# Group-norm statistics moved from VectorE to ScalarE accumulator outputs, with rescheduled side-bank uses and output stores issued from the ScalarE queue

A Trainium2 kernel in raw Bass, reviewed for correctness before it was run.

## The reference

~~~python
import numpy as np
import jax
import jax.numpy as jnp
def _softmax(x, axis=-1):
    return jax.nn.softmax(x, axis=axis)
def _gelu(x):
    return jax.nn.gelu(x, approximate=True)
def _silu(x):
    return jax.nn.silu(x)
def _sigmoid(x):
    return jax.nn.sigmoid(x)
def _layernorm(x, axis=-1, eps=1e-05):
    m = jnp.mean(x, axis=axis, keepdims=True)
    v = jnp.var(x, axis=axis, keepdims=True)
    return (x - m) / jnp.sqrt(v + eps)
def _scatter_add(tgt, idx, src, axis=0):
    return tgt.at[idx].add(src)
def _segment_sum(src, seg, n):
    return jax.ops.segment_sum(src, seg, n)
kernel_name = 'mk_conv_preact_d2_conv_nhwc384_r4_81de7d'
def setup_inputs(seed: int=0):
    np.random.seed(seed)
    _w = jnp.asarray
    def _rec_inputs():
        import jax
        import jax.numpy as jnp
        _gk = jax.random.key(seed)
        x = -0.0001476 + 0.9999 * jax.random.normal(jax.random.fold_in(_gk, 1), (32, 56, 56, 96), jnp.float32)
        return x
    x = _rec_inputs()
    def _L0_conv_setup():
        import jax, jax.numpy as jnp
        import numpy as np
        B, H, W, C = (32, 56, 56, 96)
        HEADS, K, PAD, STRIDE = (12, 3, 1, 2)
        KK = K * K
        key = jax.random.key(seed)
        ks = jax.random.split(key, 5)
        x = jax.random.normal(ks[0], (B, H, W, C), jnp.float32)
        W_v = jax.random.normal(ks[1], (C, C), jnp.float32) / np.float32(np.sqrt(C))
        W_a = jax.random.normal(ks[2], (C, KK * KK * HEADS), jnp.float32) / np.float32(np.sqrt(C))
        b_a = jnp.zeros((KK * KK * HEADS,), jnp.float32)
        W_o = jax.random.normal(ks[3], (C, C), jnp.float32) / np.float32(np.sqrt(C))
        b_o = jnp.zeros((C,), jnp.float32)
        return {'x': x, 'W_v': W_v, 'W_a': W_a, 'b_a': b_a, 'W_o': W_o, 'b_o': b_o}
    _L0_conv_all = _L0_conv_setup()
    _L0_conv_in = {k: v for k, v in _L0_conv_all.items() if k in ('W_v', 'W_a', 'b_a', 'W_o', 'b_o')}
    del _L0_conv_all
    def _L1_conv_setup():
        import jax, jax.numpy as jnp
        import numpy as np
        from jax import lax
        key = jax.random.key(seed)
        k1, k2 = jax.random.split(key)
        x = jax.random.normal(k1, (16, 28, 28, 96), dtype=jnp.float32)
        w = jax.random.normal(k2, (3, 3, 96, 1), dtype=jnp.float32)
        return {'x': x, 'w': w}
    _L1_conv_all = _L1_conv_setup()
    _L1_conv_in = {k: v for k, v in _L1_conv_all.items() if k in ('w',)}
    del _L1_conv_all
    return {'x': x, 'L0_conv_W_v': _L0_conv_in['W_v'], 'L0_conv_W_a': _L0_conv_in['W_a'], 'L0_conv_b_a': _L0_conv_in['b_a'], 'L0_conv_W_o': _L0_conv_in['W_o'], 'L0_conv_b_o': _L0_conv_in['b_o'], 'L1_conv_w': _L1_conv_in['w']}
def reference(x, L0_conv_W_v, L0_conv_W_a, L0_conv_b_a, L0_conv_W_o, L0_conv_b_o, L1_conv_w):
    import jax
    import jax.numpy as jnp
    def _L0_conv_ref(x, W_v, W_a, b_a, W_o, b_o):
        import jax, jax.numpy as jnp
        import numpy as np
        B, H, W, C = (32, 56, 56, 96)
        HEADS, K, PAD, STRIDE = (12, 3, 1, 2)
        KK = K * K
        b, hh, ww, c = x.shape
        hd = c // HEADS
        h, w = (-(-hh // STRIDE), -(-ww // STRIDE))
        scale = hd ** (-0.5)
        ii = (jnp.arange(h) * STRIDE)[:, None] + jnp.arange(K)
        jj = (jnp.arange(w) * STRIDE)[:, None] + jnp.arange(K)
        v = x @ W_v
        v_pad = jnp.pad(v, ((0, 0), (PAD, PAD), (PAD, PAD), (0, 0)))
        v_patch = v_pad[:, ii[:, :, None, None], jj[None, None, :, :], :]
        v_un = v_patch.transpose(0, 1, 3, 2, 4, 5).reshape(b, h * w, KK, HEADS, hd).transpose(0, 3, 1, 2, 4)
        x_pool = x.reshape(b, h, STRIDE, w, STRIDE, c).mean(axis=(2, 4))
        a = x_pool @ W_a + b_a
        a = a.reshape(b, h * w, HEADS, KK, KK).transpose(0, 2, 1, 3, 4)
        a = jax.nn.softmax(a * scale, axis=-1)
        out = jnp.einsum('bnpqk,bnpkd->bnpqd', a, v_un)
        out = out.transpose(0, 2, 3, 1, 4).reshape(b, h, w, K, K, c).transpose(0, 1, 3, 2, 4, 5)
        folded = jnp.zeros((b, hh + 2 * PAD, ww + 2 * PAD, c), x.dtype)
        folded = folded.at[:, ii[:, :, None, None], jj[None, None, :, :], :].add(out)
        y = folded[:, PAD:PAD + hh, PAD:PAD + ww, :]
        return y @ W_o + b_o
    def _L1_conv_ref(x, w):
        import jax, jax.numpy as jnp
        import numpy as np
        from jax import lax
        kh, kw, C, mult = w.shape
        w_clip = jnp.clip(w, -1.0, 1.0)
        binary_kernel = w_clip + lax.stop_gradient(jnp.sign(w_clip) - w_clip)
        k = binary_kernel.reshape(kh, kw, 1, C * mult)
        out = lax.conv_general_dilated(x, k, window_strides=(1, 1), padding='SAME', rhs_dilation=(1, 1), dimension_numbers=('NHWC', 'HWIO', 'NHWC'), feature_group_count=C)
        return out
    def _gn(v, G=32, eps=1e-05):
        B_, H_, W_, C_ = v.shape
        g = v.reshape(B_, H_, W_, G, C_ // G)
        m = jnp.mean(g, axis=(1, 2, 4), keepdims=True)
        s = jnp.var(g, axis=(1, 2, 4), keepdims=True)
        return ((g - m) / jnp.sqrt(s + eps)).reshape(v.shape)
    def _ln_c(v, eps=1e-06):
        m = jnp.mean(v, axis=-1, keepdims=True)
        s = jnp.var(v, axis=-1, keepdims=True)
        return (v - m) / jnp.sqrt(s + eps)
    def _ln_t(v, eps=1e-05):
        m = jnp.mean(v, axis=-1, keepdims=True)
        s = jnp.var(v, axis=-1, keepdims=True)
        return (v - m) / jnp.sqrt(s + eps)
    def _to_tokens(v):
        B_, H_, W_, C_ = v.shape
        return v.reshape(B_, H_ * W_, C_)
    def _from_tokens(t, like):
        return t.reshape(like.shape)
    x = x + _L0_conv_ref(_gn(x), L0_conv_W_v, L0_conv_W_a, L0_conv_b_a, L0_conv_W_o, L0_conv_b_o)
    x = x + _L1_conv_ref(_gn(x), L1_conv_w)
    return x
_drawn_inputs = setup_inputs
def setup_inputs(seed=0):
    import zlib
    import numpy as np
    out = dict(_drawn_inputs(seed))
    spreads = {'L0_conv_b_a': (0.0, 0.58), 'L0_conv_b_o': (0.0, 0.1)}
    factors = {}
    for name, (base, spread) in spreads.items():
        noise = np.random.default_rng([zlib.crc32(name.encode()), seed]).standard_normal(out[name].shape)
        drawn = base * np.exp(spread * noise) if base else spread * noise
        out[name] = jnp.asarray(drawn.astype(out[name].dtype))
    for name, factor in factors.items():
        out[name] = (out[name] * factor).astype(out[name].dtype)
    return out
~~~

## The kernel before

This version passed the check below.

~~~python
import concourse.bass as bass
from concourse import mybir
from contextlib import ExitStack
BATCH, SIDE, CH = 32, 56, 96
HEADS, DIM, TAPS = 12, 8, 3
GROUP = 3
WIN = SIDE // 2
GRID = WIN + 1
PIX = SIDE * SIDE
PAD_P = SIDE + 2
PAD_V = SIDE + 3
TP, TT = 112, PIX // 112
HALF = WIN // 2
UNIT = HALF * WIN
ROWS = (HALF + 1, HALF)
PIX0 = (0, SIDE // 2 - 1)
PIXN = (SIDE // 2 + 2, SIDE // 2 + 1)
V_ROWS = 2 * (HALF - 1) + 5
KK = TAPS * TAPS
QN = KK * HEADS
PN = TAPS * HEADS
CHUNK = 448
SCALE = float(DIM) ** -0.5
AXIS = {
    0: [(0, [(0, 1, 0)]), (1, [(0, 1, 1)]), (2, [(0, 1, 2)])],
    1: [(0, [(0, 2, 0)]), (1, [(0, 2, 1)]), (2, [(0, 2, 2), (1, 0, 0)]), (3, [(1, 0, 1)]), (4, [(1, 0, 2)])],
}
CLASSES = [(1, 1), (1, 0), (0, 1), (0, 0)]
TERMS = [(c, rv, cv, [(r, cols[0], TAPS if len(cols) == 2 else cols[0][1]) for r in rows])
         for c, (pr, pc) in enumerate(CLASSES) for rv, rows in AXIS[pr] for cv, cols in AXIS[pc]]
SLOTS = len(TERMS) // 2
NOT_PRE = (0, 4, 14, 24, 30, 31)
LAST = [max(n for n, t in enumerate(TERMS) if t[0] == c) // 2 for c in range(4)]
BODY = 2 * SLOTS
LAG = 3
PRODUCTS = 4
V_CUTS = ((0, 8, 16, 23, 30), (0, 8, 15, 22, 29))
PARTS = 2
STACKED = PARTS * (TAPS + 1) * HEADS
SELS = TAPS + 1
PART_UP = 4096.0
PRE = [s for s in range(SLOTS) if TERMS[2 * s][0] == TERMS[2 * s + 1][0] and s not in NOT_PRE]
def both(t, *what):
    return [(t, 0, what[0], 0, *what[1:]), ((t + SLOTS) % BODY, (t + SLOTS) // BODY, what[0], 1, *what[1:])]
def in_order(pieces):
    return sorted(pieces, key=lambda p: p[0])
V, LOG, IN, OUT, GA, GB = "values", "logits", "in", "out", "mean", "var"
USES = in_order(
    [p for k in range(4) for p in both(SLOTS + k, V, k)]
    + [p for k in range(KK) for p in both(min(17 + k, 24), LOG, k)]
    + [(5 + k // 2, 0, IN, 0, k) for k in range(7)] + [(57 + k, 0, OUT, 0, k) for k in range(7)]
    + [(8, 0, GA, 1, 0), (10, 0, GB, 1, 0), (12, 0, GA, 0, 0), (13, 0, GB, 0, 0)])
assert len(USES) % 2 == 0
MAX, SUM, INV = "max", "sum", "invert"
SOFT = in_order([p for what, ats in ((MAX, (25, 26, 26, 27)), (SUM, (38, 39, 39, 40)), (INV, (40, 41)))
                 for n, at in enumerate(ats) for p in both(at, what, n)])
SUB, MUL, LOW = "subtract", "multiply", "low"
FINE = in_order([p for k in range(KK) for p in both(28 + k, SUB, k)] + [p for n, (what, k) in enumerate((
    (MUL, 0), (MUL, 1), (MUL, 2), (MUL, 3), (MUL, 4), (MUL, 5), (LOW, 0), (LOW, 1), (LOW, 2),
    (MUL, 6), (MUL, 7), (MUL, 8), (LOW, 3), (LOW, 4), (LOW, 5), (LOW, 6), (LOW, 7), (LOW, 8)))
    for p in both(43 + n * 17 // 18, what, k)])
EXP, UP, HIGH = "exponential", "scale up", "high"
SMOOTH = in_order([p for n in range(3) for p in both(31 + 3 * n, EXP, n)] + both(42, UP, 0)
                  + [p for n, at in enumerate((46, 49, 53)) for p in both(at, HIGH, n)])
NORMED, POOLED = (14, 44), (15, 45)
TAP_SLOTS = (list(range(13, 25)) + list(range(28, 38)) + list(range(42, 56)))
assert len(TAP_SLOTS) == 36 == 4 * KK
def pre_no(g):
    h, s = divmod(g, SLOTS)
    return h * len(PRE) + PRE.index(s) + 1
def done(pieces, home, *what):
    n = next(n for n, p in enumerate(pieces) if p[2:] == what)
    return upto(len(pieces), home + pieces[n][1], n + 1)
def upto(per_body, i, n):
    return (i + 1) * per_body + n
def build_program(nc, x, W_v, W_a, b_a, W_o, b_o, w_conv, ident, group, select, out):
    F32, F16 = mybir.dt.float32, mybir.dt.float16
    ALU, ACT, AX = mybir.AluOpType, mybir.ActivationFunctionType, mybir.AxisListType
    ctx = ExitStack()
    with ctx:
        def sb(name, shape, dt=F32):
            return ctx.enter_context(nc.sbuf_tensor(name, shape, dt))
        def sem(name):
            return ctx.enter_context(nc.semaphore(name))
        idn = sb("idn", [TP, TP])
        grp = sb("grp", [CH, CH])
        sel = sb("sel", [STACKED, SELS, CH], F16)
        wv = sb("wv", [CH, CH])
        wo = sb("wo", [CH, CH])
        wa = sb("wa", [CH, KK, KK, HEADS])
        ba = sb("ba", [QN, KK])
        bo = sb("bo", [CH, 1])
        wc = sb("wc", [CH, KK])
        sg = sb("sg", [CH, KK])
        sg2 = sb("sg2", [CH, KK])
        half_neg = sb("half_neg", [CH, 1])
        eps = sb("eps", [CH, 1])
        tok_in = sb("tok_in", [TP, TT, CH])
        tok_out = sb("tok_out", [TP, 2, 4, CH])
        X0 = sb("X0", [CH, PIX])
        XN = sb("XN", [CH, PIXN[0], SIDE])
        X1 = sb("X1", [CH, SIDE, SIDE])
        ACC = sb("ACC", [CH, SIDE, SIDE])
        XP = sb("XP", [CH, PAD_P, PAD_P])
        VAL = [sb(f"VAL{h}", [CH, V_ROWS, PAD_V]) for h in range(2)]
        pc = sb("pc", [CH, PIXN[0], WIN])
        pooled = sb("pooled", [CH, ROWS[0], WIN])
        att = [sb(f"att{h}", [QN, KK, ROWS[h] * WIN]) for h in range(2)]
        top = [sb(f"top{h}", [QN, ROWS[h] * WIN]) for h in range(2)]
        parts = [sb(f"part{p}", [QN, KK, ROWS[0], GRID], F16) for p in range(PARTS)]
        stack = [sb(f"stack{h}", [STACKED, TAPS, KK, HALF + 1, GRID], F16) for h in range(2)]
        prod = sb("prod", [CH, PRODUCTS, 2, UNIT])
        stats = sb("stats", [CH, 2, 7, 6])
        mv = sb("mv", [CH, 2, 2])
        nmean = sb("nmean", [CH, 2])
        dev = sb("dev", [CH, 2])
        dev2 = sb("dev2", [CH, 2])
        gvar = sb("gvar", [CH, 2])
        gve = sb("gve", [CH, 2])
        rstd = sb("rstd", [CH, 2])
        shift = sb("shift", [CH, 2])
        bc = [ctx.enter_context(nc.psum_tensor(f"bc{b}", [128, 2, 512], F32)) for b in range(2)]
        acc = [ctx.enter_context(nc.psum_tensor(f"acc{b}", [128, 512], F32)) for b in range(2)]
        side = [ctx.enter_context(nc.psum_tensor(f"side{b}", [128, 512], F32)) for b in range(2)]
        weights_in = sem("weights_in")
        weights_up = sem("weights_up")
        pads_zero = sem("pads_zero")
        bcast_full = sem("bcast_full")
        prod_ready = sem("prod_ready")
        summed = sem("summed")
        y_added = sem("y_added")
        side_full = sem("side_full")
        side_read = sem("side_read")
        xn_ready = sem("xn_ready")
        pool_step = sem("pool_step")
        soft_step = sem("soft_step")
        fine_step = sem("fine_step")
        smooth_step = sem("smooth_step")
        pre_added = sem("pre_added")
        stacked = [sem(f"stacked{h}") for h in range(2)]
        gn_chunk = sem("gn_chunk")
        gn_stat = sem("gn_stat")
        gn_dev = sem("gn_dev")
        gn_scale = sem("gn_scale")
        acc_init = sem("acc_init")
        x1_init = sem("x1_init")
        xp_ready = sem("xp_ready")
        tapped = sem("tapped")
        x_in = sem("x_in")
        y_out = [sem(f"y_out{b}") for b in range(2)]
        N_W = 8 + KK
        N_PADS = 9
        RESTACK = 16 * 4 * PARTS * TAPS // 2
        x_v = x.rearrange("b h w c -> b (h w) c").rearrange("b (p t) c -> b p t c", t=TT)
        out_v = out.rearrange("b h w c -> b (h w) c").rearrange("b (p t) c -> b p t c", t=TT)
        X0t = X0[:, :].rearrange("c (p t) -> c t p", t=TT)
        ACCf = ACC[:, :, :].rearrange("c h w -> c (h w)")
        ACCt = ACCf.rearrange("c (p t) -> c t p", t=TT)
        X0i = X0[:, :].rearrange("c (h w) -> c h w", w=SIDE)
        wa_in = X1[:, :, :].rearrange("c h w -> c (h w)")[:, 0:KK * QN]
        def a4(h):
            return att[h][:, :, :].rearrange("r k (i j) -> r k i j", j=WIN)
        def use_on(use, s1, s2, cv):
            _, late, kind, which, _ = use
            if kind == OUT or (kind in (GA, GB) and which == 1):
                return cv
            return s2 if late else s1
        def store_no(i, k):
            return 16 * ((4 - k % 2) * (i - 1) + k // 2 + 1)
        def until(eng, sm, value):
            if not isinstance(value, int) or value > 0:
                eng.wait_ge(sm, value)
        def skip(eng, sm, n=1):
            eng.drain().then_inc(sm, n)
        def steps(eng, body):
            body(-1, True, False, False)
            body(0, True, True, False)
            with eng.Fori(1, BATCH - 1) as i:
                body(i, True, True, True)
            body(BATCH - 1, False, True, True)
            body(BATCH, False, False, True)
        block = ctx.enter_context(nc.Block())
        @block.sync
        def _(sp):
            for dst, src in ((idn[:, :], ident), (grp[:, :], group), (wv[:, :], W_v), (wo[:, :], W_o),
                             (bo[:, :], b_o.rearrange("(c o) -> c o", o=1)),
                             (wa_in, W_a)):
                sp.dma_start(dst, src).then_inc(weights_in, 16)
            sp.dma_start(tok_in[0:STACKED, 0:SELS, :], select).then_inc(weights_in, 16)
            ba_v = b_a.rearrange("(n q k) -> q n k", n=HEADS, q=KK)
            for q in range(KK):
                sp.dma_start(ba[q * HEADS:(q + 1) * HEADS, :], ba_v[q]).then_inc(weights_in, 16)
            sp.dma_start(wc[:, :], w_conv).then_inc(weights_in, 16)
            for b in range(2):
                sp.sem_inc(y_out[b], 16)
            sp.wait_ge(weights_up, 2)
            def restack(home, h):
                for p, (sm, pieces, last) in enumerate(((smooth_step, SMOOTH, (HIGH, h, 2)), (fine_step, FINE, (LOW, h, KK - 1)))):
                    until(sp, sm, done(pieces, home, *last))
                    for q in range(TAPS):
                        sp.dma_start(stack[h][p * PN:(p + 1) * PN, q, :, 0:ROWS[h], :],
                                     parts[p][q * PN:(q + 1) * PN, :, 0:ROWS[h], :]).then_inc(stacked[h], 16)
                        row = PARTS * PN + p * HEADS
                        n = ROWS[h] * GRID - 1
                        sp.dma_start(
                            stack[h][row:row + HEADS, q].rearrange("r (a b) i j -> r a b (i j)", b=TAPS)[:, :, 2, 0:n],
                            parts[p][q * PN:q * PN + HEADS].rearrange("r (a b) i j -> r a b (i j)", b=TAPS)[:, :, 0, 1:n + 1],
                        ).then_inc(stacked[h], 16)
            def body(i, s1, s2, cv):
                if s1:
                    until(sp, side_full, done(USES, i - 1, IN, 0, 6))
                    sp.dma_start(tok_in[:, :, :], x_v[i + 1]).then_inc(x_in, 16)
                if s2:
                    restack(i - 1, 1)
                if s1:
                    restack(i, 0)
                if cv:
                    for k in range(7):
                        until(sp, side_read, done(USES, i, OUT, 0, k))
                        sp.dma_start(out_v[i - 1, :, 4 * k:4 * k + 4, :], tok_out[:, k % 2, :, :]).then_inc(y_out[k % 2], 16)
            steps(sp, body)
            for b in range(2):
                sp.wait_ge(y_out[b], store_no(BATCH + 1, b))
        @block.gpsimd
        def _(pool):
            nc.gpsimd.memset(half_neg[:, :], -0.5).then_inc(pads_zero, 1)
            nc.gpsimd.memset(eps[:, :], 1e-5).then_inc(pads_zero, 1)
            nc.gpsimd.memset(XP[:, :, :], 0.0).then_inc(pads_zero, 1)
            for h in range(2):
                nc.gpsimd.memset(VAL[h][:, :, :], 0.0).then_inc(pads_zero, 1)
                nc.gpsimd.memset(stack[h][:, :, :, :, :], 0.0).then_inc(pads_zero, 1)
            for p in range(PARTS):
                nc.gpsimd.memset(parts[p][:, :, :, :], 0.0).then_inc(pads_zero, 1)
            pool.wait_ge(pads_zero, N_PADS)
            def pooling(i, h):
                n = 0 if h == 0 else 2
                until(pool, xn_ready, upto(2, i, h + 1))
                until(pool, pool_step, upto(4, i, n))
                r0 = 2 * (HALF if h else 0) - PIX0[h]
                nr = 2 * ROWS[h]
                xv = XN[:, r0:r0 + nr, :].rearrange("c r (w two) -> c r w two", two=2)
                nc.gpsimd.tensor_tensor(pc[:, 0:nr, :], xv[:, :, :, 0], xv[:, :, :, 1],
                                        ALU.add).then_inc(pool_step, 1)
                until(pool, pool_step, upto(4, i, n + 1))
                until(pool, side_full, done(USES, i if h else i - 1, LOG, 1 - h, KK - 1))
                pv = pc[:, 0:nr, :].rearrange("c (r two) w -> c r two w", two=2)
                nc.gpsimd.tensor_tensor(pooled[:, 0:ROWS[h], :], pv[:, :, 0, :], pv[:, :, 1, :],
                                        ALU.add).then_inc(pool_step, 1)
            def fine(home, what, h, k):
                if what == SUB:
                    if k == 0:
                        until(pool, soft_step, done(SOFT, home, MAX, h, 3))
                    nc.gpsimd.tensor_tensor(att[h][:, k, :], att[h][:, k, :], top[h][:, :],
                                            ALU.subtract).then_inc(fine_step, 1)
                elif what == MUL:
                    if k == 0:
                        until(pool, smooth_step, done(SMOOTH, home, UP, h, 0))
                    nc.gpsimd.tensor_tensor(att[h][:, k, :], att[h][:, k, :], top[h][:, :],
                                            ALU.mult).then_inc(fine_step, 1)
                else:
                    until(pool, smooth_step, done(SMOOTH, home, HIGH, h, k // 3))
                    nc.gpsimd.tensor_tensor(parts[1][:, k, 0:ROWS[h], 0:WIN], a4(h)[:, k], parts[0][:, k, 0:ROWS[h], 0:WIN],
                                            ALU.subtract).then_inc(fine_step, 1)
            def pre_add(i, g):
                until(pool, prod_ready, upto(BODY, i, g + 1))
                p = prod[:, g % PRODUCTS, :, :]
                nc.gpsimd.tensor_tensor(p[:, 0, :], p[:, 0, :], p[:, 1, :], ALU.add).then_inc(pre_added, 1)
            def norm_scale(i, g):
                n = 0 if g else 3
                c = slice(g, g + 1)
                until(pool, side_read, done(USES, i, GB, g, 0))
                nc.gpsimd.tensor_tensor(gve[:, c], eps[:, :], gvar[:, c], ALU.subtract).then_inc(gn_scale, 1)
                until(pool, gn_scale, upto(6, i, n + 1))
                nc.gpsimd.tensor_tensor(rstd[:, c], gve[:, c], half_neg[:, :], ALU.pow).then_inc(gn_scale, 1)
                until(pool, gn_scale, upto(6, i, n + 2))
                nc.gpsimd.tensor_tensor(shift[:, c], nmean[:, c], rstd[:, c], ALU.mult).then_inc(gn_scale, 1)
            def body(i, s1, s2, cv):
                for g in range(BODY):
                    h, s = divmod(g, SLOTS)
                    for at, late, *what in FINE:
                        if at == g:
                            if s2 if late else s1:
                                fine(i - late, *what)
                            else:
                                skip(pool, fine_step)
                    for at, do, sm, n, which in ((11, lambda: norm_scale(i, 1), gn_scale, 3, cv),
                                                 (14, lambda: norm_scale(i, 0), gn_scale, 3, s1),
                                                 (POOLED[0], lambda: pooling(i, 0), pool_step, 2, s1),
                                                 (POOLED[1], lambda: pooling(i, 1), pool_step, 2, s1)):
                        if at == g:
                            if which:
                                do()
                            else:
                                skip(pool, sm, n)
                    if s in PRE:
                        if s2:
                            pre_add(i, g)
                        elif s == PRE[0]:
                            skip(pool, pre_added, len(PRE))
            steps(pool, body)
        @block.scalar
        def _(act):
            act.wait_ge(weights_in, 16 * N_W)
            act.wait_ge(pads_zero, N_PADS)
            def read_use(i, n, late, kind, which, k):
                bank = side[n % 2]
                until(act, side_full, upto(len(USES), i, n + 1))
                if kind == V:
                    h = which
                    r0, r1 = V_CUTS[h][k], V_CUTS[h][k + 1]
                    if k == 0:
                        until(act, prod_ready, upto(BODY, i, 0 if h else SLOTS))
                    top_row = 1 - h
                    ins = nc.scalar.activation(
                        VAL[h][:, top_row + r0:top_row + r1, 1:1 + SIDE],
                        bank[0:CH, 0:(r1 - r0) * SIDE].rearrange("c (r w) -> c r w", w=SIDE), ACT.Identity)
                elif kind == LOG:
                    h, cols = which, ROWS[which] * WIN
                    until(act, fine_step, done(FINE, i - 1, LOW, h, k))
                    ins = nc.scalar.activation(att[h][:, k, :], bank[0:QN, 0:cols],
                                               ACT.Identity, bias=ba[:, k:k + 1])
                elif kind == IN:
                    if k == 0:
                        until(act, x1_init, upto(1, i, 1))
                    ins = nc.scalar.activation(X0t[:, 4 * k:4 * k + 4, :],
                                               bank[0:CH, 0:4 * TP].rearrange("c (t p) -> c t p", t=4), ACT.Identity)
                elif kind == OUT:
                    act.wait_ge(y_out[k % 2], store_no(i, k))
                    ins = nc.scalar.activation(tok_out[:, k % 2, :, :],
                                               bank[0:TP, 0:4 * CH].rearrange("p (t c) -> p t c", t=4), ACT.Identity)
                else:
                    g = which
                    ins = nc.scalar.activation((nmean if kind == GA else gvar)[:, g:g + 1], bank[0:CH, 0:1],
                                               ACT.Identity)
                ins.then_inc(side_read, 1)
            def smooth(home, what, h, n):
                if what == EXP:
                    a = att[h][:, 3 * n:3 * n + 3, :]
                    until(act, fine_step, done(FINE, home, SUB, h, 3 * n + 2))
                    ins = nc.scalar.activation(a, a, ACT.Exp, scale=SCALE)
                elif what == UP:
                    until(act, soft_step, done(SOFT, home, INV, h, 1))
                    ins = nc.scalar.activation(top[h][:, :], top[h][:, :], ACT.Identity, scale=PART_UP)
                else:
                    until(act, fine_step, done(FINE, home, MUL, h, 3 * n + 2))
                    if n == 0:
                        until(act, stacked[1 - h], RESTACK * (home + 1 + h))
                        until(act, bcast_full, upto(BODY, home, BODY if h else SLOTS))
                    ins = nc.scalar.activation(parts[0][:, 3 * n:3 * n + 3, 0:ROWS[h], 0:WIN], a4(h)[:, 3 * n:3 * n + 3],
                                               ACT.Identity)
                ins.then_inc(smooth_step, 1)
            def normed(i, h):
                if h == 0:
                    until(act, gn_scale, upto(6, i, 6))
                until(act, pool_step, upto(4, i, 2 * h))
                until(act, side_read, done(USES, i if h else i - 1, V, 1 - h, 3))
                rows = slice(PIX0[h], PIX0[h] + PIXN[h])
                nc.scalar.activation(XN[:, 0:PIXN[h], :], X0i[:, rows, :], ACT.Identity,
                                     bias=shift[:, 0:1], scale=rstd[:, 0:1]).then_inc(xn_ready, 1)
            def start_acc(i):
                until(act, y_added, upto(8, i, 0))
                nc.scalar.activation(ACC[:, :, :], X1[:, :, :], ACT.Identity).then_inc(acc_init, 1)
            def start_x1(i):
                until(act, acc_init, upto(1, i, 1))
                until(act, side_read, done(USES, i - 1, IN, 0, 6))
                nc.scalar.activation(X1[:, :, :], X0i, ACT.Identity, bias=bo[:, 0:1]).then_inc(x1_init, 1)
            def rimmed(i):
                until(act, gn_scale, upto(6, i, 3))
                nc.scalar.activation(XP[:, 1:1 + SIDE, 1:1 + SIDE], ACC[:, :, :], ACT.Identity,
                                     bias=shift[:, 1:2], scale=rstd[:, 1:2]).then_inc(xp_ready, 1)
            def body(i, s1, s2, cv):
                more = [(3, start_acc, (i,), acc_init, cv), (4, start_x1, (i,), x1_init, s2),
                        (12, rimmed, (i,), xp_ready, cv)]
                more += [(NORMED[h], normed, (i, h), xn_ready, s1) for h in range(2)]
                more += [(at, smooth, (i - late, *what), smooth_step, s2 if late else s1) for at, late, *what in SMOOTH]
                for g in range(BODY):
                    for n, use in enumerate(USES):
                        if use[0] == g:
                            if use_on(use, s1, s2, cv):
                                read_use(i, n, *use[1:])
                            else:
                                skip(act, side_read)
                    for at, do, what, sm, on in more:
                        if at == g:
                            if on:
                                do(*what)
                            else:
                                skip(act, sm)
            steps(act, body)
        @block.vector
        def _(dve):
            dve.wait_ge(weights_in, 16 * N_W)
            nc.vector.tensor_scalar(wa[:, :, :, :], wa_in.rearrange("c (n q k) -> c k q n", n=HEADS, q=KK),
                                    0.25, None, ALU.mult).then_inc(weights_up, 1)
            nc.vector.tensor_copy(sel[:, :, :], tok_in[0:STACKED, 0:SELS, :]).then_inc(weights_up, 1)
            nc.vector.tensor_scalar(wc[:, :], wc[:, :], -1.0, 1.0, ALU.max, ALU.min).then_inc(weights_up, 1)
            dve.wait_ge(weights_up, 3)
            nc.vector.tensor_scalar(sg[:, :], wc[:, :], 0.0, None, ALU.is_gt).then_inc(weights_up, 1)
            nc.vector.tensor_scalar(sg2[:, :], wc[:, :], 0.0, None, ALU.is_lt).then_inc(weights_up, 1)
            dve.wait_ge(weights_up, 5)
            nc.vector.tensor_tensor(sg[:, :], sg[:, :], sg2[:, :], ALU.subtract).then_inc(weights_up, 1)
            dve.wait_ge(weights_up, 6)
            nc.vector.tensor_tensor(sg[:, :], sg[:, :], wc[:, :], ALU.subtract).then_inc(weights_up, 1)
            dve.wait_ge(weights_up, 7)
            nc.vector.tensor_tensor(sg[:, :], sg[:, :], wc[:, :], ALU.add).then_inc(weights_up, 1)
            dve.wait_ge(weights_up, 8)
            dve.wait_ge(pads_zero, N_PADS)
            def product(i, g):
                h, s = divmod(g, SLOTS)
                if s == 0:
                    until(dve, side_read, done(USES, i - 1, V, h, 3))
                (_, r0, c0, _), (_, r1, c1, _) = TERMS[2 * s:2 * s + 2]
                v0 = VAL[h][:, r0:r0 + 2 * HALF - 1:2, c0:c0 + 2 * WIN - 1:2]
                v = bass.AP(v0.tensor, v0.offset, [v0.ap[0], [(r1 - r0) * PAD_V + c1 - c0, 2], *v0.ap[1:]])
                until(dve, bcast_full, upto(BODY, i, g + 1))
                until(dve, summed, upto(BODY, i, g + 1 - PRODUCTS))
                b = bc[g % 2][0:CH, :, 0:UNIT].rearrange("c a (i j) -> c a i j", j=WIN)
                nc.vector.tensor_tensor(prod[:, g % PRODUCTS, :, :].rearrange("c a (i j) -> c a i j", j=WIN),
                                        b, v, ALU.mult).then_inc(prod_ready, 1)
            def add_class(i, h, c):
                until(dve, summed, upto(BODY, i, h * SLOTS + LAST[c] + 1))
                if h == 0 and c == 0:
                    until(dve, x1_init, upto(1, i, 1))
                pr, pq = CLASSES[c]
                r0 = 2 * HALF * h + pr
                xv = X1[:, r0:r0 + 2 * HALF - 1:2, pq:pq + 2 * WIN - 1:2]
                nc.vector.tensor_tensor(xv, acc[c % 2][0:CH, 0:UNIT].rearrange("c (i j) -> c i j", j=WIN), xv,
                                        ALU.add).then_inc(y_added, 1)
            def soft(home, what, h, n):
                w = ROWS[h] * WIN
                c = slice(n * w // 4, (n + 1) * w // 4)
                by_window = att[h][:, :, :].rearrange("r k n -> r n k")
                if what == MAX:
                    if n == 0:
                        until(dve, side_read, done(USES, home, LOG, h, KK - 1))
                        until(dve, fine_step, done(FINE, home - 1, MUL, h, KK - 1))
                    ins = nc.vector.tensor_reduce(top[h][:, c], by_window[:, c, :], AX.X, ALU.max)
                elif what == SUM:
                    if n == 0:
                        until(dve, smooth_step, done(SMOOTH, home, EXP, h, 2))
                    ins = nc.vector.tensor_reduce(top[h][:, c], by_window[:, c, :], AX.X, ALU.add)
                else:
                    c = slice(n * w // 2, (n + 1) * w // 2)
                    until(dve, soft_step, done(SOFT, home, SUM, h, 2 * n + 1))
                    ins = nc.vector.reciprocal(top[h][:, c], top[h][:, c])
                ins.then_inc(soft_step, 1)
            def channel_stats(i, g, k):
                if g:
                    until(dve, acc_init, upto(1, i, 1))
                else:
                    until(dve, side_read, done(USES, i, IN, 0, 6))
                src = ACCf if g else X0[:, :]
                nc.vector.bn_stats(stats[:, g, k, :], src[:, CHUNK * k:CHUNK * (k + 1)]).then_inc(gn_chunk, 1)
            def channel_means(i, g):
                nc.vector.bn_aggr(mv[:, g, :], stats[:, g, :, :].rearrange("c a b -> c (a b)")).then_inc(gn_stat, 1)
            def group_dev(i, g):
                n = 0 if g else 2
                c = slice(g, g + 1)
                until(dve, side_read, done(USES, i, GA, g, 0))
                until(dve, gn_stat, upto(4, i, n + 1))
                nc.vector.tensor_tensor(dev[:, c], mv[:, g, 0:1], nmean[:, c], ALU.add).then_inc(gn_dev, 1)
                until(dve, gn_dev, upto(2, i, 1 if g else 2))
                nc.vector.scalar_tensor_tensor(dev2[:, c], dev[:, c], dev[:, c], mv[:, g, 1:2], ALU.mult,
                                               ALU.add).then_inc(gn_stat, 1)
            def tap(i, n):
                t, part = divmod(n, 4)
                ty, tx = divmod(t, TAPS)
                r0 = part * (SIDE // 4)
                if n == 0:
                    until(dve, xp_ready, upto(1, i, 1))
                until(dve, tapped, upto(36, i, n - 3))
                a = ACC[:, r0:r0 + SIDE // 4, :]
                nc.vector.scalar_tensor_tensor(a, XP[:, r0 + ty:r0 + ty + SIDE // 4, tx:tx + SIDE], sg[:, t:t + 1], a,
                                               ALU.mult, ALU.add).then_inc(tapped, 1)
            add_at = {min(LAST[c] + LAG + 1, SLOTS - 1): c for c in range(3)}
            def body(i, s1, s2, cv):
                plan = [(at, soft, (i - late, *what), soft_step, s2 if late else s1) for at, late, *what in SOFT]
                plan += [(4 + k // 3, channel_stats, (i, 1, k), gn_chunk, cv) for k in range(7)]
                plan += [(7, channel_means, (i, 1), gn_stat, cv), (9, group_dev, (i, 1), gn_stat, cv)]
                plan += [(9 + k // 4, channel_stats, (i, 0, k), gn_chunk, s1) for k in range(7)]
                plan += [(11, channel_means, (i, 0), gn_stat, s1), (12, group_dev, (i, 0), gn_stat, s1)]
                plan += [(at, tap, (i, n), tapped, cv) for n, at in enumerate(TAP_SLOTS)]
                for g in range(BODY):
                    h, s = divmod(g, SLOTS)
                    if g == 7 and cv:
                        until(dve, gn_chunk, upto(14, i, 7))
                    if g == 11 and s1:
                        until(dve, gn_chunk, upto(14, i, 14))
                    if s2:
                        product(i, g)
                    elif s == 0 and s1:
                        skip(dve, prod_ready, SLOTS)
                        skip(dve, y_added, 4)
                    if s2 and s in add_at:
                        add_class(i, h, add_at[s])
                    if s == 2 and (s2 if h else cv):
                        add_class(i if h else i - 1, 1 - h, 3)
                    for at, do, what, sm, on in plan:
                        if at == g:
                            if on:
                                do(*what)
                            else:
                                if do is group_dev:
                                    skip(dve, gn_dev)
                                skip(dve, sm)
            steps(dve, body)
        @block.tensor
        def _(pe):
            pe.wait_ge(weights_in, 16 * N_W)
            pe.wait_ge(weights_up, 2)
            pe.wait_ge(pads_zero, N_PADS)
            def fill_use(i, n, late, kind, which, k):
                bank = side[n % 2]
                until(pe, side_read, upto(len(USES), i, n - 1))
                if kind == V:
                    h = which
                    r0, r1 = V_CUTS[h][k], V_CUTS[h][k + 1]
                    if k == 0:
                        until(pe, xn_ready, upto(2, i - late, h + 1))
                    last = nc.tensor.matmul(bank[0:CH, 0:(r1 - r0) * SIDE], wv[:, :], XN[:, r0:r1, :],
                                            start=True, stop=True)
                elif kind == LOG:
                    h = which
                    if k == 0:
                        until(pe, pool_step, upto(4, i, 2 * h + 2))
                    last = nc.tensor.matmul(bank[0:QN, 0:ROWS[h] * WIN], wa[:, k, :, :],
                                            pooled[:, 0:ROWS[h], :], start=True, stop=True)
                elif kind == IN:
                    if k == 0:
                        until(pe, x_in, 16 * (i + 2))
                    for t in range(4):
                        last = nc.tensor.transpose(bank[0:CH, t * TP:(t + 1) * TP], tok_in[:, 4 * k + t, :], idn[:, :])
                elif kind == OUT:
                    if k == 0:
                        until(pe, tapped, upto(36, i, 36))
                    for t in range(4):
                        last = nc.tensor.transpose(bank[0:TP, t * CH:(t + 1) * CH], ACCt[:, 4 * k + t, :],
                                                   idn[0:CH, 0:CH])
                else:
                    g = which
                    until(pe, gn_stat, upto(4, i, (0 if g else 2) + (1 if kind == GA else 2)))
                    src = mv[:, g, 0:1] if kind == GA else dev2[:, g:g + 1]
                    last = nc.tensor.matmul(bank[0:CH, 0:1], grp[:, :], src, start=True, stop=True)
                last.then_inc(side_full, 1)
            def broadcast(i, g):
                h, s = divmod(g, SLOTS)
                if s == 0:
                    until(pe, stacked[h], RESTACK * (i + 1))
                until(pe, prod_ready, upto(BODY, i, g - 1))
                for a in range(2):
                    _, _, _, who = TERMS[2 * s + a]
                    for n, ((si, qi, ki), (sj, qj, kj), which) in enumerate(who):
                        last = nc.tensor.matmul(
                            bc[g % 2][0:CH, a, 0:UNIT], sel[:, which, :],
                            stack[h][:, qi, ki * TAPS + kj, si:si + HALF, sj:sj + WIN],
                            start=(n == 0), stop=(n == len(who) - 1))
                last.then_inc(bcast_full, 1)
            def add_up(i, g):
                h, s = divmod(g, SLOTS)
                if s in PRE:
                    until(pe, pre_added, upto(2 * len(PRE), i, pre_no(g)))
                else:
                    until(pe, prod_ready, upto(BODY, i, g + 1))
                for a in range(1 if s in PRE else 2):
                    t = 2 * s + a
                    c = TERMS[t][0]
                    first = t == 0 or TERMS[t - 1][0] != c
                    if first:
                        until(pe, y_added, upto(8, i, 4 * h + c - 1))
                    last = nc.tensor.matmul(acc[c % 2][0:CH, 0:UNIT], wo[:, :], prod[:, g % PRODUCTS, a, :],
                                            start=first, stop=s == LAST[c] and (s in PRE or t == 2 * s + 1 or TERMS[t + 1][0] != c))
                last.then_inc(summed, 1)
            def body(i, s1, s2, cv):
                for g in range(BODY):
                    h, s = divmod(g, SLOTS)
                    if s2:
                        broadcast(i, g)
                        if g >= LAG:
                            add_up(i, g - LAG)
                    elif s1 and s == 0:
                        skip(pe, bcast_full, SLOTS)
                        skip(pe, summed, SLOTS)
                    if g < LAG and cv:
                        add_up(i - 1, BODY + g - LAG)
                    for n, use in enumerate(USES):
                        if use[0] == g:
                            if use_on(use, s1, s2, cv):
                                fill_use(i, n, *use[1:])
                            else:
                                skip(pe, side_full)
            steps(pe, body)
_INS = ["x", "L0_conv_W_v", "L0_conv_W_a", "L0_conv_b_a", "L0_conv_W_o", "L0_conv_b_o", "L1_conv_w"]
def kernel(**inputs):
    import numpy as np
    from concourse import bacc
    from concourse.bass_utils import run_bass_kernel_spmd
    ident = np.eye(TP, dtype=np.float32)
    chan = np.arange(CH)
    group = np.where(chan[:, None] // GROUP == chan[None, :] // GROUP, np.float32(-1.0 / GROUP), np.float32(0.0))
    row = np.arange(STACKED)
    shifted = row >= PARTS * PN
    head = row % HEADS == chan[:, None] // DIM
    column = np.where(shifted, TAPS, row // HEADS % TAPS)
    fed = [column == q for q in range(TAPS)] + [(column == TAPS - 1) | shifted]
    select = np.ascontiguousarray((np.stack(fed)[:, None, :] & head[None]).transpose(2, 0, 1)) * np.float32(1 / PART_UP)
    nc = bacc.Bacc("TRN2", target_bir_lowering=False, num_devices=1)
    arrays, args = {}, []
    for name in _INS:
        arrays["in_" + name] = np.ascontiguousarray(inputs[name])
    arrays["in_L1_conv_w"] = np.ascontiguousarray(np.asarray(inputs["L1_conv_w"]).reshape(KK, CH).T)
    arrays["ident"], arrays["group"], arrays["select"] = ident, group, select
    for name, a in arrays.items():
        args.append(nc.dram_tensor(name, a.shape, mybir.dt.from_np(a.dtype), kind="ExternalInput").ap())
    args.append(nc.dram_tensor("out", (BATCH, SIDE, SIDE, CH), mybir.dt.float32, kind="ExternalOutput").ap())
    build_program(nc, *args)
    r = run_bass_kernel_spmd(nc, [arrays], core_ids=[0])
    return r.results[0]["out"]
~~~

## The change

The change takes the group-norm statistics off VectorE, which is busy with products and taps. ScalarE passes that already touch the data now also emit sums through `accum_out`. One group matmul turns the sums into minus the mean, a `Square` pass with that bias gives squared deviations, and a second group matmul gives minus the variance. XP and XN serve as scratch outputs for the squares, the side-bank uses are reordered to start normalisation earlier, and the output stores move from the sync queue to ScalarE's own queue.

~~~diff
--- before.py
+++ after.py
@@ -47,10 +47,12 @@
 V, LOG, IN, OUT, GA, GB = "values", "logits", "in", "out", "mean", "var"
 USES = in_order(
     [p for k in range(4) for p in both(SLOTS + k, V, k)]
     + [p for k in range(KK) for p in both(min(17 + k, 24), LOG, k)]
-    + [(5 + k // 2, 0, IN, 0, k) for k in range(7)] + [(57 + k, 0, OUT, 0, k) for k in range(7)]
-    + [(8, 0, GA, 1, 0), (10, 0, GB, 1, 0), (12, 0, GA, 0, 0), (13, 0, GB, 0, 0)])
+    + [(5, 0, GA, 1, 0), (8, 0, GB, 1, 0)]
+    + [(at, 0, IN, 0, k) for k, at in enumerate((6, 7, 8, 9, 9, 10, 10))]
+    + [(11, 0, GA, 0, 0), (13, 0, GB, 0, 0)]
+    + [(57 + k, 0, OUT, 0, k) for k in range(7)])
 assert len(USES) % 2 == 0
 MAX, SUM, INV = "max", "sum", "invert"
 SOFT = in_order([p for what, ats in ((MAX, (25, 26, 26, 27)), (SUM, (38, 39, 39, 40)), (INV, (40, 41)))
                  for n, at in enumerate(ats) for p in both(at, what, n)])
@@ -109,13 +111,12 @@
         top = [sb(f"top{h}", [QN, ROWS[h] * WIN]) for h in range(2)]
         parts = [sb(f"part{p}", [QN, KK, ROWS[0], GRID], F16) for p in range(PARTS)]
         stack = [sb(f"stack{h}", [STACKED, TAPS, KK, HALF + 1, GRID], F16) for h in range(2)]
         prod = sb("prod", [CH, PRODUCTS, 2, UNIT])
-        stats = sb("stats", [CH, 2, 7, 6])
-        mv = sb("mv", [CH, 2, 2])
+        sums = sb("sums", [CH, 2, 7])
+        squares = sb("squares", [CH, 2, 2])
+        spill = sb("spill", [CH, 7])
         nmean = sb("nmean", [CH, 2])
-        dev = sb("dev", [CH, 2])
-        dev2 = sb("dev2", [CH, 2])
         gvar = sb("gvar", [CH, 2])
         gve = sb("gve", [CH, 2])
         rstd = sb("rstd", [CH, 2])
         shift = sb("shift", [CH, 2])
@@ -137,11 +138,9 @@
         fine_step = sem("fine_step")
         smooth_step = sem("smooth_step")
         pre_added = sem("pre_added")
         stacked = [sem(f"stacked{h}") for h in range(2)]
-        gn_chunk = sem("gn_chunk")
-        gn_stat = sem("gn_stat")
-        gn_dev = sem("gn_dev")
+        gn_square = sem("gn_square")
         gn_scale = sem("gn_scale")
         acc_init = sem("acc_init")
         x1_init = sem("x1_init")
         xp_ready = sem("xp_ready")
@@ -164,8 +163,10 @@
             _, late, kind, which, _ = use
             if kind == OUT or (kind in (GA, GB) and which == 1):
                 return cv
             return s2 if late else s1
+        def chunks(kind, g):
+            return 1 if g else (7 if kind == GA else 2)
         def store_no(i, k):
             return 16 * ((4 - k % 2) * (i - 1) + k // 2 + 1)
         def until(eng, sm, value):
             if not isinstance(value, int) or value > 0:
@@ -213,12 +214,8 @@
                 if s2:
                     restack(i - 1, 1)
                 if s1:
                     restack(i, 0)
-                if cv:
-                    for k in range(7):
-                        until(sp, side_read, done(USES, i, OUT, 0, k))
-                        sp.dma_start(out_v[i - 1, :, 4 * k:4 * k + 4, :], tok_out[:, k % 2, :, :]).then_inc(y_out[k % 2], 16)
             steps(sp, body)
             for b in range(2):
                 sp.wait_ge(y_out[b], store_no(BATCH + 1, b))
         @block.gpsimd
@@ -282,10 +279,10 @@
                             if s2 if late else s1:
                                 fine(i - late, *what)
                             else:
                                 skip(pool, fine_step)
-                    for at, do, sm, n, which in ((11, lambda: norm_scale(i, 1), gn_scale, 3, cv),
-                                                 (14, lambda: norm_scale(i, 0), gn_scale, 3, s1),
+                    for at, do, sm, n, which in ((8, lambda: norm_scale(i, 1), gn_scale, 3, cv),
+                                                 (13, lambda: norm_scale(i, 0), gn_scale, 3, s1),
                                                  (POOLED[0], lambda: pooling(i, 0), pool_step, 2, s1),
                                                  (POOLED[1], lambda: pooling(i, 1), pool_step, 2, s1)):
                         if at == g:
                             if which:
@@ -322,18 +319,23 @@
                 elif kind == IN:
                     if k == 0:
                         until(act, x1_init, upto(1, i, 1))
                     ins = nc.scalar.activation(X0t[:, 4 * k:4 * k + 4, :],
-                                               bank[0:CH, 0:4 * TP].rearrange("c (t p) -> c t p", t=4), ACT.Identity)
+                                               bank[0:CH, 0:4 * TP].rearrange("c (t p) -> c t p", t=4), ACT.Identity,
+                                               accum_out=sums[:, 0, k:k + 1])
                 elif kind == OUT:
                     act.wait_ge(y_out[k % 2], store_no(i, k))
                     ins = nc.scalar.activation(tok_out[:, k % 2, :, :],
                                                bank[0:TP, 0:4 * CH].rearrange("p (t c) -> p t c", t=4), ACT.Identity)
                 else:
                     g = which
-                    ins = nc.scalar.activation((nmean if kind == GA else gvar)[:, g:g + 1], bank[0:CH, 0:1],
-                                               ACT.Identity)
+                    n_in = chunks(kind, g)
+                    ins = nc.scalar.activation(spill[:, 0:n_in], bank[0:CH, 0:n_in], ACT.Identity,
+                                               accum_out=(nmean if kind == GA else gvar)[:, g:g + 1])
                 ins.then_inc(side_read, 1)
+            def store(i, k):
+                until(act, side_read, done(USES, i, OUT, 0, k))
+                act.dma_start(out_v[i - 1, :, 4 * k:4 * k + 4, :], tok_out[:, k % 2, :, :]).then_inc(y_out[k % 2], 16)
             def smooth(home, what, h, n):
                 if what == EXP:
                     a = att[h][:, 3 * n:3 * n + 3, :]
                     until(act, fine_step, done(FINE, home, SUB, h, 3 * n + 2))
@@ -358,9 +360,24 @@
                 nc.scalar.activation(XN[:, 0:PIXN[h], :], X0i[:, rows, :], ACT.Identity,
                                      bias=shift[:, 0:1], scale=rstd[:, 0:1]).then_inc(xn_ready, 1)
             def start_acc(i):
                 until(act, y_added, upto(8, i, 0))
-                nc.scalar.activation(ACC[:, :, :], X1[:, :, :], ACT.Identity).then_inc(acc_init, 1)
+                nc.scalar.activation(ACC[:, :, :], X1[:, :, :], ACT.Identity, accum_out=sums[:, 1, 0:1]).then_inc(acc_init, 1)
+            def square_1(i):
+                until(act, side_read, done(USES, i, GA, 1, 0))
+                until(act, tapped, upto(36, i, 0))
+                nc.scalar.activation(XP[:, 1:1 + SIDE, 1:1 + SIDE], ACC[:, :, :], ACT.Square, bias=nmean[:, 1:2],
+                                     accum_out=squares[:, 1, 0:1]).then_inc(gn_square, 1)
+            def square_0(i, n):
+                if n == 0:
+                    until(act, side_read, done(USES, i, GA, 0, 0))
+                    until(act, pool_step, upto(4, i, 0))
+                    until(act, side_read, done(USES, i - 1, V, 1, 3))
+                else:
+                    until(act, gn_square, upto(3, i, 2))
+                rows = slice(n * WIN, (n + 1) * WIN)
+                nc.scalar.activation(XN[:, 0:WIN, :], X0i[:, rows, :], ACT.Square, bias=nmean[:, 0:1],
+                                     accum_out=squares[:, 0, n:n + 1]).then_inc(gn_square, 1)
             def start_x1(i):
                 until(act, acc_init, upto(1, i, 1))
                 until(act, side_read, done(USES, i - 1, IN, 0, 6))
                 nc.scalar.activation(X1[:, :, :], X0i, ACT.Identity, bias=bo[:, 0:1]).then_inc(x1_init, 1)
@@ -369,9 +386,10 @@
                 nc.scalar.activation(XP[:, 1:1 + SIDE, 1:1 + SIDE], ACC[:, :, :], ACT.Identity,
                                      bias=shift[:, 1:2], scale=rstd[:, 1:2]).then_inc(xp_ready, 1)
             def body(i, s1, s2, cv):
                 more = [(3, start_acc, (i,), acc_init, cv), (4, start_x1, (i,), x1_init, s2),
-                        (12, rimmed, (i,), xp_ready, cv)]
+                        (5, square_1, (i,), gn_square, cv), (9, rimmed, (i,), xp_ready, cv),
+                        (11, square_0, (i, 0), gn_square, s1), (11, square_0, (i, 1), gn_square, s1)]
                 more += [(NORMED[h], normed, (i, h), xn_ready, s1) for h in range(2)]
                 more += [(at, smooth, (i - late, *what), smooth_step, s2 if late else s1) for at, late, *what in SMOOTH]
                 for g in range(BODY):
                     for n, use in enumerate(USES):
@@ -379,8 +397,10 @@
                             if use_on(use, s1, s2, cv):
                                 read_use(i, n, *use[1:])
                             else:
                                 skip(act, side_read)
+                            if use[2] == OUT and cv:
+                                store(i, use[4])
                     for at, do, what, sm, on in more:
                         if at == g:
                             if on:
                                 do(*what)
@@ -443,26 +463,8 @@
                     c = slice(n * w // 2, (n + 1) * w // 2)
                     until(dve, soft_step, done(SOFT, home, SUM, h, 2 * n + 1))
                     ins = nc.vector.reciprocal(top[h][:, c], top[h][:, c])
                 ins.then_inc(soft_step, 1)
-            def channel_stats(i, g, k):
-                if g:
-                    until(dve, acc_init, upto(1, i, 1))
-                else:
-                    until(dve, side_read, done(USES, i, IN, 0, 6))
-                src = ACCf if g else X0[:, :]
-                nc.vector.bn_stats(stats[:, g, k, :], src[:, CHUNK * k:CHUNK * (k + 1)]).then_inc(gn_chunk, 1)
-            def channel_means(i, g):
-                nc.vector.bn_aggr(mv[:, g, :], stats[:, g, :, :].rearrange("c a b -> c (a b)")).then_inc(gn_stat, 1)
-            def group_dev(i, g):
-                n = 0 if g else 2
-                c = slice(g, g + 1)
-                until(dve, side_read, done(USES, i, GA, g, 0))
-                until(dve, gn_stat, upto(4, i, n + 1))
-                nc.vector.tensor_tensor(dev[:, c], mv[:, g, 0:1], nmean[:, c], ALU.add).then_inc(gn_dev, 1)
-                until(dve, gn_dev, upto(2, i, 1 if g else 2))
-                nc.vector.scalar_tensor_tensor(dev2[:, c], dev[:, c], dev[:, c], mv[:, g, 1:2], ALU.mult,
-                                               ALU.add).then_inc(gn_stat, 1)
             def tap(i, n):
                 t, part = divmod(n, 4)
                 ty, tx = divmod(t, TAPS)
                 r0 = part * (SIDE // 4)
@@ -474,19 +476,11 @@
                                                ALU.mult, ALU.add).then_inc(tapped, 1)
             add_at = {min(LAST[c] + LAG + 1, SLOTS - 1): c for c in range(3)}
             def body(i, s1, s2, cv):
                 plan = [(at, soft, (i - late, *what), soft_step, s2 if late else s1) for at, late, *what in SOFT]
-                plan += [(4 + k // 3, channel_stats, (i, 1, k), gn_chunk, cv) for k in range(7)]
-                plan += [(7, channel_means, (i, 1), gn_stat, cv), (9, group_dev, (i, 1), gn_stat, cv)]
-                plan += [(9 + k // 4, channel_stats, (i, 0, k), gn_chunk, s1) for k in range(7)]
-                plan += [(11, channel_means, (i, 0), gn_stat, s1), (12, group_dev, (i, 0), gn_stat, s1)]
                 plan += [(at, tap, (i, n), tapped, cv) for n, at in enumerate(TAP_SLOTS)]
                 for g in range(BODY):
                     h, s = divmod(g, SLOTS)
-                    if g == 7 and cv:
-                        until(dve, gn_chunk, upto(14, i, 7))
-                    if g == 11 and s1:
-                        until(dve, gn_chunk, upto(14, i, 14))
                     if s2:
                         product(i, g)
                     elif s == 0 and s1:
                         skip(dve, prod_ready, SLOTS)
@@ -499,10 +493,8 @@
                         if at == g:
                             if on:
                                 do(*what)
                             else:
-                                if do is group_dev:
-                                    skip(dve, gn_dev)
                                 skip(dve, sm)
             steps(dve, body)
         @block.tensor
         def _(pe):
@@ -537,11 +529,16 @@
                         last = nc.tensor.transpose(bank[0:TP, t * CH:(t + 1) * CH], ACCt[:, 4 * k + t, :],
                                                    idn[0:CH, 0:CH])
                 else:
                     g = which
-                    until(pe, gn_stat, upto(4, i, (0 if g else 2) + (1 if kind == GA else 2)))
-                    src = mv[:, g, 0:1] if kind == GA else dev2[:, g:g + 1]
-                    last = nc.tensor.matmul(bank[0:CH, 0:1], grp[:, :], src, start=True, stop=True)
+                    if kind == GB:
+                        until(pe, gn_square, upto(3, i, 1 if g else 3))
+                    elif g:
+                        until(pe, acc_init, upto(1, i, 1))
+                    else:
+                        until(pe, side_read, done(USES, i, IN, 0, 6))
+                    src = (sums if kind == GA else squares)[:, g, 0:chunks(kind, g)]
+                    last = nc.tensor.matmul(bank[0:CH, 0:chunks(kind, g)], grp[:, :], src, start=True, stop=True)
                 last.then_inc(side_full, 1)
             def broadcast(i, g):
                 h, s = divmod(g, SLOTS)
                 if s == 0:
@@ -595,9 +592,9 @@
     from concourse import bacc
     from concourse.bass_utils import run_bass_kernel_spmd
     ident = np.eye(TP, dtype=np.float32)
     chan = np.arange(CH)
-    group = np.where(chan[:, None] // GROUP == chan[None, :] // GROUP, np.float32(-1.0 / GROUP), np.float32(0.0))
+    group = np.where(chan[:, None] // GROUP == chan[None, :] // GROUP, np.float32(-1.0 / (GROUP * PIX)), np.float32(0.0))
     row = np.arange(STACKED)
     shifted = row >= PARTS * PN
     head = row % HEADS == chan[:, None] // DIM
     column = np.where(shifted, TAPS, row // HEADS % TAPS)
~~~

## The check

The check is the build for the chip, then a run in the instruction-level simulator with its race detector on. The run must end, and the outputs must be finite and agree with the reference within bounds. The ways it can end:

A. it passes
B. a data race: two accesses to the same memory (SBUF, PSUM or DRAM) that nothing orders, a PSUM bank conflict among them
C. a semaphore race: a wait that different increments can meet, or an increment or clear that is not ordered with a wait and can change what the wait sees
D. deadlock or hang: instructions wait on each other for ever, whether the build finds the cycle, the simulator stops, or the run times out
E. NaN or inf turns up in an output or on the way
F. wrong values: finite, but they differ from the reference by more than the check allows
G. a read of memory that was never written or still holds another tile's data, or an access out of bounds
H. the build refuses the kernel: no space, an operand or instruction that the hardware rules do not allow, or a check of the builder such as low-precision accumulation
I. the chip stops the program with an error

## The review, before the run

**Side-bank order.** SLOTS is 32 and BODY is 64. USES now holds 44 pieces in this order: V1 0–3, GA1 4, IN0 5, IN1 6, GB1 7, IN2–IN6 8–12, GA0 13, GB0 14, LOG0 15–23, V0 24–27, LOG1 28–36, OUT 37–43. The count is even, so `side[n % 2]` alternates across bodies. `until(pe, side_read, upto(len(USES), i, n - 1))` still protects each bank.

**`gn_square`.** There are three increments per body on ScalarE: `square_1` at slot 5 and two `square_0` at slot 11. Each is replaced by a one-count skip when off. PE waits for 1 (GB1) or 3 (GB0), and the second `square_0` waits for 2. The counts match in bodies -1, 0, 31 and 32.

**`sums`, `squares`.**
- GA0 reads seven columns after `done(USES, i, IN, 0, 6)`. GA1 reads one column after `acc_init`. GB reads one or two columns after `gn_square`.
- The next body's overwrite follows ScalarE's wait on `side_full` for the same matmul. All columns read have been written.

**`spill`.** The close pair is GA0 and GB0, indices 13 and 14, where the bank rotation alone does not order the two writes. GB0's matmul waits for `gn_square` 3, and `square_0` waits for GA0's `side_read`, so they are ordered.

**`nmean`, `gvar`.** `square_g` waits for its GA read, and Pool waits for GB. The next overwrite comes after `rimmed` or `normed` has waited on `gn_scale`.

**XP as scratch.** `square_1` waits `until(act, tapped, upto(36, i, 0))`, so every tap of the previous body is done. `rimmed` overwrites XP after `gn_scale` 3, which follows GB1, which follows `square_1`. Only the interior is written, so the zero rim survives.

**XN as scratch.**
- `square_0` waits for the previous body's pooling (`pool_step` `upto(4, i, 0)`) and for V1's last read (`upto(44, i, 4)`).
- The second half waits for the first, and `normed` follows `gn_scale` 6. Rows 0–27 fit in XN's 30.

**ACC and X0.** `square_1` reads ACC after start_acc → `acc_init` → PE GA1 → `side_full`. Tap 0 writes ACC only after `xp_ready`. `square_0` reads X0 after all seven IN reads. Nothing else on VectorE leaned on the removed `gn_chunk`/`gn_stat` waits: products, class adds, softmax and taps keep their own.

**Deadlock.**
- ScalarE slot 5 needs PE slot 5, which needs products through 3.
- `rimmed` at slot 9 needs Pool slot 8, which needs GB1 read at ScalarE slot 8 and PE slot 8. PE slot 8 needs products through 6 and pre-adds through 5.
- VectorE's late SUM at slot 6 needs EXP from ScalarE slot 5, which sits after `square_1` but before any later slot.
- `normed` at 14 needs Pool 13, which needs GB0 at ScalarE 13. PE 13 needs pre-adds only through Pool 10. No cycle found.

**Stores.**
- `store` waits for the OUT read it follows, then issues the DMA.
- The buffer's next writer waits `store_no(i, k)`: 16 initial plus 16 per earlier store, four per body for buffer 0 and three for buffer 1.
- Only one store per semaphore is in flight. ScalarE's first wait for 16 also orders SP's initial `sem_inc` before any DMA increment.
- SP's final targets are 16·129 and 16·97, which match 32 bodies. ScalarE is an allowed HWDGE issuer.

**Numerics.** `group` is now -1/(3·3136). The seven chunks of 448 add to 3136, so `nmean` is minus the mean. `Square` with that bias, summed and grouped, gives minus the variance, and `eps - gvar` stays positive. Two-pass fp32 is at least as sound as before.

**Build.** New tiles are smaller than those removed, and operands are fp32 [CH, 1] or short rows. No reference to a removed semaphore remains.

**Least trust.** The least certain point is `accum_out` over multi-dimensional outputs. It must overwrite rather than add to memory, sum all free dimensions, and land before the attached increment. The Trainium skill's ScalarE activation tables page says the fp32 results are added along the free dimension into the engine's accumulator, which fits this use. Register-based DMA addresses on ScalarE's loop come second.

Chances: A 0.83, B 0.05, C 0.02, D 0.03, E 0.01, F 0.03, G 0.01, H 0.02, I 0.00.

Forecast: A.

## The result

The version passed the check.

## Which parts matter

Each of these was run through the same check:

- the change without its part at lines 362 to 383 (from `nc.scalar.activation(ACC[:, :, :], X1[:, :, :], ACT.Identity).then_inc`) of the kernel before: deadlocked ("DeadlockException: Deadlock detected! / simulate(): machine quiescent with 18 timeline(s) still parked — deadlock: /   core 0 I-1111: parked on DeviceAcquire { device: Engine { engine: Activation, component: WAIT_STAGE }, role: OTHER, parts: DeviceParts { mask: 65535, mode: 0 } }")

## Why

The version passed the build and the simulator with its race detector on. One partial run decides one point: the change without its part at lines 362 to 383 deadlocked. What follows comes from reading the code, unless that run is named.

**The left-out part.** It holds the `accum_out` on `start_acc`, the ScalarE squares, their places in the schedule with `rimmed` moved to slot 9, and the call to `store`.
- In body -1 only `s1` is true, so GA1 and GB1 are skipped.
- On TensorE, GA0 comes at slot 11. GB0 comes at slot 13 with `until(pe, gn_square, upto(3, i, 1 if g else 3))`, which is a wait for 3.
- On ScalarE, the GA0 read and then both `square_0` calls come at slot 11. The GB0 read comes at slot 13.
- Without the squares and their skips, nothing increments `gn_square`. By this reading TensorE stops at GB0, and ScalarE's GB0 read and Pool's `norm_scale(i, 0)` stop behind it.
- The printed message names only a parked Activation stage, so the first wait is inferred. The missing stores would also starve `y_out`, but only later.

**Semaphore counts.** Each body adds three to `gn_square`, by an activation or by a `skip`. Bodies -1 to 31 give 99, and body 32 waits for 100 at GB1, which `square_1` supplies. A missing `skip` for `square_1` in body -1 would leave the second `square_0` one short of its wait for 2, and ScalarE would hang there (not run).

**Pool and TensorE order.**
- `norm_scale(i, 1)` stands at Pool slot 8 and waits for GB1's read. TensorE reaches GB1 in slot 8 after `add_up(i, 5)`, which waits for `pre_add` 5. That lies earlier on Pool, so there is no cycle.
- Within a Pool slot `norm_scale` precedes `pre_add`. At slot 5 or earlier it would therefore stand ahead of the `pre_add` that TensorE needs, and close a cycle (not run).
- `norm_scale(i, 0)` stands at 13. Slot 10 is in `PRE`, so slot 10 or earlier would close the same kind of cycle (not run).

**Scratch use of XP and XN.**
- `square_1` waits `until(act, tapped, upto(36, i, 0))`, so all taps of the previous body are done. `rimmed` then rewrites the interior after `gn_scale` 3, which lies behind GB1 and so behind the square.
- Only `1:1 + SIDE` is written, so the zero rim stays. Squares written over the rim would have given wrong border taps (not run).
- The second half of `square_0` waits for `gn_square` 2 before it overwrites XN, and `normed` waits for `gn_scale` 6.

**`spill`.** GA0 and GB0 have indices 13 and 14, which the bank rotation alone does not order. GB0's matmul waits for the squares, and the squares wait for GA0's `side_read`.

**Stores.** `store` waits for its own `side_read` before the DMA. The next writer of the buffer waits for `store_no(i, k)`: 16 at the first use in body 1, and 80 (k = 0) or 64 (k = 1) in body 2. The final targets are 16·129 and 16·97.

**Numerics.** The seven chunk sums cover 3136 pixels, and the factor is now `-1.0 / (GROUP * PIX)`. The squares are taken about the group mean, so `eps - gvar` is eps plus a variance. Leaving the old factor with sums in place of means would give wrong values (not run).

**Not settled.** No run removed a single wait, so it is open which of them are needed and which only repeat an order that the `side_full` chain already gives. No timing is shown.

## On a chip

The pass does not show that ScalarE's accumulator results are in memory on silicon when the attached increment fires, nor how long the added activations take; no run shown settles either. For the moved stores, the Trainium skill's DMA page allows HWDGE issue from ACT and says only the full 16 means that the data has landed, which is how the code waits on `y_out`.

## The review in hindsight

The forecast of A was right. The deciding step was the deadlock trace, which put each wait beside the other engine's position: "PE slot 8 needs products through 6 and pre-adds through 5", and the same for slot 13 with pre-adds through Pool 10. Together with three `gn_square` increments per body, skips included, that closed the likeliest ways to hang.

The review also caught the close pair on `spill`, where the bank rotation does not order GA0 and GB0, and found the real chain through `square_0`. It named `accum_out` as least trusted. The pass supports its reading of it in the simulator. No real flaw was found in the review.

## What to carry to other kernels

When work moves from one engine to another, list every new semaphore's increments per body, skips included, and place each wait against the other engine's program order; the run with the ScalarE part left out deadlocked. When a live buffer doubles as scratch, check that waits order its last readers before the scratch write and the real write after it. When accumulator sums replace means, check the scale factor and the number of columns together.
